# A change to a kernel

A Trainium2 kernel in Tile. Each change is traced through the code before it is run; then its result is given, and at the end why.

## The inputs

From the reference program:

~~~python
kernel_name = 'mk_adj_ffn_d1_adj_256_b60fc5'
~~~

The reference program's inputs, by name, type and shape:

~~~text
x: float32 [4096, 256]
adj: float32 [4096, 4096]
L0_gnn_neigh_W: float32 [256, 256]
L0_gnn_lin_W: float32 [256, 512]
L0_ffn_ln1_w: float32 [256]
L0_ffn_ln2_w: float32 [256]
L0_ffn_wq: float32 [256, 256]
L0_ffn_wk: float32 [128, 256]
L0_ffn_wv: float32 [128, 256]
L0_ffn_wo: float32 [256, 256]
L0_ffn_router_w: float32 [8, 256]
L0_ffn_w1: float32 [8, 682, 256]
L0_ffn_w2: float32 [8, 256, 682]
L0_ffn_w3: float32 [8, 682, 256]
~~~

## The kernel

This version passes the check below. Parts that the changes do not touch are left out, as marked.

~~~python
from contextlib import ExitStack
import concourse.bass as bass
import concourse.tile as tile
from concourse import mybir
from concourse.masks import make_identity, make_causal_mask
from concourse._compat import with_exitstack
F32 = mybir.dt.float32
I32 = mybir.dt.int32
SP = mybir.EngineType.SP
AF = mybir.ActivationFunctionType
ALU = mybir.AluOpType
AX = mybir.AxisListType
PSUM = bass.MemoryType.PSUM
P = 128
N = 4096
C = 256
NB = 8
TB = 4
NH, NKV, HD = 4, 2, 64
HEAD_ORDER = (0, 2, 1, 3)
NE = 8
HID = 682
NF = 5
TAIL = HID - NF * P
T0 = 64
ORDER = (3, 0, 4, 1, 5, 2, 6, 7)
# ... lines 27 to 30 left out
GR = 256
SM = 128
NA = -((NE * (GR - 1) - 2 * (N - 512)) // GR)
NW = -((NE * (GR - 1) - 2 * N) // GR)
# ... lines 35 to 37 left out
TURNS = list(range(ALONE)) + [
    g for _, g in sorted(
        ((g - first + 0.5) / (end - first), g)
        for first, end in ((ALONE, NW - LAST), (NW, NG)) for g in range(first, end)
    )
] + list(range(NW - LAST, NW))
PADS = 512 + SM
REG = N + SM
ROW = C + 1 + NE
@with_exitstack
def fast_kernel(
    ctx: ExitStack,
    tc: tile.TileContext,
    x: bass.AP,
    adj: bass.AP,
    neigh_w: bass.AP,
    lin_t: bass.AP,
    wqkv: bass.AP,
    wo_t: bass.AP,
    router_t: bass.AP,
    ln1: bass.AP,
    ln2: bass.AP,
    w13: bass.AP,
    w2: bass.AP,
    cos: bass.AP,
    sin: bass.AP,
    out: bass.AP,
    flag: bass.AP,
):
    nc = tc.nc
    ctx.enter_context(tc.manual_schedule())
    const = ctx.enter_context(tc.tile_pool(name="const", bufs=1))
# ... lines 70 to 73 left out
    nc.gpsimd.affine_select(
        out=tri, in_=tri, pattern=[[1, P]], compare_op=ALU.is_gt, fill=0.0,
        base=0, channel_multiplier=-1,
    )
    ones = const.tile([P, P], F32, name="ones")
    nc.gpsimd.memset(ones, 1.0)
    run = [const.tile([P, NE], F32, name=f"run{b}") for b in range(NB + 1)]
# ... lines 81 to 87 stand in the diff
    half = const.tile([P, TB, 1], F32, name="half")
    nc.gpsimd.memset(half, -0.5)
    experts = const.tile([P, TB, NE], F32, name="experts")
    for e in range(NE):
        nc.gpsimd.memset(experts[:, :, e : e + 1], float(e))
    wo_sb = const.tile([P, 2, C], F32, name="wo_sb")
# ... lines 94 to 121 left out
    def power(dst, src, scale, eps):
        nc.gpsimd.tensor_scalar(dst, src, scale, eps, op0=ALU.mult, op1=ALU.add)
# ... lines 124 to 130 left out
    kvp = kv_scope.enter_context(tc.tile_pool(name="kv", bufs=1))
    kT = [kvp.tile([P, 512], F32, name=f"kT{b}") for b in range(NB)]
    vv = [kvp.tile([P, TB, NKV * HD], F32, name=f"vv{b}") for b in range(NB)]
    def rotated(pool, b, t, hT, pj, ro, r2, cs, sn):
# ... lines 135 to 151 left out
        sq = r2.rearrange("p h s d -> p h (s d)")
# ... lines 153 to 164 left out
    with (
        tc.tile_pool(name="gw", bufs=1) as gw,
        tc.tile_pool(name="adjs", bufs=4) as adjs,
        tc.tile_pool(name="gx", bufs=2) as gx,
        tc.tile_pool(name="g_acc", bufs=4, space=PSUM) as p_acc,
        tc.tile_pool(name="g_tr", bufs=2, space=PSUM) as p_tr,
        tc.tile_pool(name="g_pj", bufs=2, space=PSUM) as p_pj,
    ):
# ... lines 173 to 221 left out
                tr = p_tr.tile([P, 2, 2, P], F32, tag="tr", name="tr")
# ... lines 223 to 236 left out
        inputs, turned = {}, {}
        def normed_x(b):
            stats(gx, b)
            power(rstd[b], mv[b][:, :, 1:2], 1.0, EPS_LN)
            inputs[b] = gx.tile([P, TB, C], F32, tag="f", name=f"f_{b}")
# ... lines 242 to 244 left out
        def turned_x(b):
            turned[b] = gx.tile([P, 2, 512], F32, tag="fT", name=f"fT_{b}")
# ... lines 247 to 282 left out
        def qkv(b):
            made = {}
            def norm():
# ... lines 286 to 292 left out
            def turn():
                made["hT"] = gx.tile([P, 2, 512], F32, tag="fT", name=f"hT_{b}")
                transposed(made["h0"], made["hT"], ln1_sb)
            def rotate(t):
                pj = p_pj.tile([P, 512], F32, tag="pj", name=f"pq_{b}_{t}")
                ro, r2 = (
                    gx.tile([P, 6, 2, HD // 2], F32, tag=tag, name=f"{tag}_{b}_{t}")
                    for tag in ("ro", "r2")
                )
                i = b * TB + t
                rotated(
                    gx, b, t, made["hT"], pj, ro, r2, cos_sb[:, i, None, :], sin_sb[:, i, None, :]
                )
                made[t] = ro
            def turn_heads(t):
                tr = p_tr.tile([P, 2, 2, P], F32, tag="tr", name=f"trq_{b}_{t}")
                heads(b, t, made.pop(t), tr)
            return {
                0: [norm], 1: [turn], 2: [lambda: rotate(0)], 3: [lambda: rotate(1)],
                4: [lambda: turn_heads(0), lambda: rotate(2)],
                5: [lambda: turn_heads(1), lambda: rotate(3)],
                6: [lambda: turn_heads(2), lambda: turn_heads(3)],
# ... lines 315 to 325 left out
        steps = {
# ... lines 327 to 332 left out
        steps[3].append(load_rest)
        aggregate(0, steps)
        for b in range(1, NB):
            aggregate(b, qkv(b - 1))
# ... lines 337 to 347 stand in the diff
        puts = []
        def scores(b, p, s):
            sb, i = divmod(s, TB)
            off = i * P if sb == b else 0
            w = 512 - off
            ps = p_sc.tile([P, 2, 512], F32, tag="sc", name=f"sc_{b}_{p}_{s}")
            for j in range(2):
                hd = slice(j * HD, (j + 1) * HD)
                nc.tensor.matmul(
                    ps[:, j, :w], kT[sb][hd, i * P : (i + 1) * P], qT[b][hd, p, off:],
                    start=True, stop=True,
                )
            pt = sp.tile([P, 2, 512], F32, tag="pt", name=f"pt_{b}_{p}_{s}")
            nc.scalar.activation(pt[:, :, :w], ps[:, :, :w], AF.Exp, scale=HD ** -0.5)
            if sb == b:
                nc.gpsimd.affine_select(
                    out=pt[:, :, 0:P], in_=pt[:, :, 0:P], pattern=[[0, 2], [1, P]],
# ... lines 365 to 389 stand in the diff
            for j in range(2):
                nc.tensor.matmul(
                    den[j * HD : (j + 1) * HD, :], ones[:, 0:HD], total[:, j, :],
                    start=True, stop=True,
# ... lines 394 to 422 stand in the diff
            if b == ORDER[-1]:
                free(put, "first sums", "the tokens of the first groups are others")
# ... lines 425 to 431 stand in the diff
                        tr[:, c, t, :], x2[:, 2 * h + t, c * P : (c + 1) * P], ident
                    )
            for c in range(2):
# ... lines 435 to 437 left out
                    AF.Copy, scale=ln2_sb[:, c : c + 1],
                )
# ... lines 440 to 446 stand in the diff
        def over(v):
            return v.to_broadcast([P, TB, NE])
# ... lines 449 to 455 stand in the diff
                        ps[32 * t : 32 * (t + 1), :], router_sb[:, c, :],
                        qT[b][:, c, t * P : (t + 1) * P],
# ... lines 458 to 469 stand in the diff
            top = small("r_top", b, 1)
            nc.vector.tensor_reduce(top, pr, AX.X, ALU.max)
# ... lines 472 to 474 left out
        def choose(b):
            pr = picks[b][1]
            tot = small("r_tot", b, 1)
            nc.vector.tensor_reduce(tot, pr, AX.X, ALU.add)
            nc.vector.reciprocal(tot, tot)
            nc.vector.tensor_mul(pr, pr, over(tot))
            def best(tag, but=None):
                m = small(f"r_m{tag}", b, 1)
                nc.vector.tensor_reduce(m, pr, AX.X, ALU.max)
                cand = small("r_cand", b)
                nc.vector.tensor_tensor(cand, pr, over(m), op=ALU.is_lt)
                nc.vector.scalar_tensor_tensor(
                    cand, cand, float(2 * NE), experts, op0=ALU.mult, op1=ALU.add
                )
                if but is not None:
                    nc.vector.scalar_tensor_tensor(
                        cand, but, float(4 * NE), cand, op0=ALU.mult, op1=ALU.add
                    )
                i = small("r_i", b, 1)
                nc.vector.tensor_reduce(i, cand, AX.X, ALU.min)
                oh = small(f"r_oh{tag}", b)
                nc.vector.tensor_tensor(oh, experts, over(i), op=ALU.is_equal)
                return m, oh
            m1, oh1 = best("1")
            nc.vector.scalar_tensor_tensor(pr, oh1, -4.0, pr, op0=ALU.mult, op1=ALU.add)
            m2, oh2 = best("2", oh1)
            den = small("r_den", b, 1)
            nc.vector.scalar_tensor_tensor(den, m1, 1e-9, m2, op0=ALU.add, op1=ALU.add)
            nc.vector.reciprocal(den, den)
            took = small("r_took", b)
            nc.vector.tensor_add(took, oh1, oh2)
            chosen[b] = oh1, oh2, m1, m2, den, took
        def place(b):
# ... lines 508 to 520 stand in the diff
            for t in range(TB):
                to = run[k + 1] if t == TB - 1 else place[:, t + 1, :]
                nc.vector.tensor_add(to, place[:, t, :], counts[:, 1, t, :])
            nc.vector.tensor_add(place, place, counts[:, 0])
            slots = ax.tile([P, 2, TB, 1], I32, tag="r_slots", name=f"slots_{b}")
            for i, oh in ((0, oh1), (1, oh2)):
                at = small("r_at", b)
                nc.vector.tensor_mul(at, oh, place)
                sl = small(f"r_sl{i}", b, 1)
                nc.vector.tensor_reduce(sl, at, AX.X, ALU.add)
# ... lines 531 to 534 left out
            nc.vector.tensor_mul(row[:, :, C + 1 : ROW], oh1, over(den))
            chosen[b] = slots
        def scaled(b, t):
            row = flats[b]
            x2 = row[:, t, 0:C]
            nc.gpsimd.tensor_scalar(x2, x2, picks[b][0][:, t], None, op0=ALU.mult)
            nc.gpsimd.iota(
                row[:, t, C : C + 1].bitcast(I32), pattern=[[0, 1]],
                base=b * 512 + t * P, channel_multiplier=1,
            )
# ... lines 545 to 548 left out
        gap = ax.tile([P, 1], F32, name="gap", bufs=1)
        def scatter(b, t, k):
            nc.gpsimd.memset(gap, 0.0)
            put = nc.gpsimd.indirect_dma_start(
                out=lists[:, :],
                out_offset=bass.IndirectOffsetOnAxis(ap=chosen[b][:, k, t, :], axis=0),
                in_=flats[b][:, t, :], in_offset=None,
            )
            free(put, "rows", "no two rows have the same place")
            join(put, "rows")
            if b == ORDER[-1]:
                free(put, "first reads", "the rows of the first groups are others")
# ... lines 561 to 583 stand in the diff
            def scales():
                stats(ax, b)
                var = mv[b][:, :, 1:2]
                power(rstd[b], var, 1.0, EPS_LN)
                power(both[b], var, *BOTH)
            def norm():
                made["h0"] = ax.tile([P, TB, ROW], F32, tag="row", name="h0_l")
                for t in range(TB):
# ... lines 592 to 598 stand in the diff
                            tr[:, c, t, :], made["h0"][:, 2 * h + t, c * P : (c + 1) * P], ident
                        )
                for c in range(2):
                    nc.scalar.activation(
                        made["hT"][:, c, h * 2 * P : (h + 1) * 2 * P],
                        tr[:, c].rearrange("p t i -> p (t i)"),
                        AF.Copy, scale=ln1_sb[:, c : c + 1],
# ... lines 606 to 640 stand in the diff
                qk2 = ax.tile([1, 2, 2], F32, tag="qk2", name="qk2", bufs=1)
                nc.vector.tensor_mul(
                    qk2, top[:, 0:4].rearrange("o (p j) -> o p j", j=2),
                    top[:, None, 4:6].to_broadcast([1, 2, 2]),
                )
                most = ax.tile([1, 1], F32, tag="most", name="most", bufs=1)
                nc.vector.tensor_reduce(most, qk2.rearrange("o p j -> o (p j)"), AX.X, ALU.max)
                nc.vector.tensor_scalar(most, most, 64.0 * LIMIT * LIMIT, None, op0=ALU.is_le)
# ... lines 649 to 663 stand in the diff
                t, pattern=[[step, n]], base=first, channel_multiplier=0,
                allow_small_or_imprecise_dtypes=True,
            )
            return t
        limits = {size: step_iota(f"limits{size}", N // size, 0, size) for size in (GR, SM)}
        groups = step_iota("groups", NG - NW, 0, 1)
        starts = {size: step_iota(f"starts{size}", NG - NW, 0, size) for size in (GR, SM)}
        base = eg.tile([P, NE + 1], F32, name="base")
        nc.gpsimd.iota(
            base, pattern=[[REG, NE + 1]], base=0, channel_multiplier=0,
            allow_small_or_imprecise_dtypes=True,
        )
        table = eg.tile([P, 2, NG], I32, name="table")
        pads_at = eg.tile([P, NE], I32, name="pads_at")
        mine = eg.tile([P, NG, NE], F32, name="mine")
        def make_table(b, whole, g0, n):
            size = GR if whole else SM
            most = N // size
            k = f"{g0}"
            left = eg.tile([P, NE], F32, tag="left", name="left" + k)
            nc.vector.tensor_sub(left, run[b], base[:, 0:NE])
            if whole:
                nc.vector.tensor_scalar(left, left, float(1 - size), None, op0=ALU.add)
            more = eg.tile([P, NE, most], F32, tag="more", name="more" + k)
            nc.vector.tensor_tensor(
                more, left[:, :, None].to_broadcast([P, NE, most]),
                limits[size][:, None, :].to_broadcast([P, NE, most]), op=ALU.is_gt,
            )
            ng = eg.tile([P, NE, 1], F32, tag="ng", name="ng" + k)
            nc.vector.tensor_reduce(ng, more, AX.X, ALU.add)
            ngf = ng.rearrange("p e o -> p (e o)")
            ends = eg.tile([P, NE], F32, tag="ends", name="ends" + k)
            nc.vector.tensor_tensor_scan(
                ends, ones[:, 0:NE], ngf, 0.0, op0=ALU.mult, op1=ALU.add
            )
            past = eg.tile([P, n, NE], F32, tag="past", name="past" + k)
            nc.vector.tensor_tensor(
                past, ends[:, None, :].to_broadcast([P, n, NE]),
                groups[:, 0:n, None].to_broadcast([P, n, NE]), op=ALU.is_le,
            )
            skip = eg.tile([P, NE], F32, tag="skip", name="skip" + k)
            nc.vector.tensor_sub(skip, base[:, 1 : NE + 1], base[:, 0:NE])
            nc.vector.scalar_tensor_tensor(
                skip, ngf, float(-size), skip, op0=ALU.mult, op1=ALU.add
            )
            which = eg.tile([P, n, 1], F32, tag="which", name="which" + k)
            nc.vector.tensor_reduce(which, past, AX.X, ALU.add)
            skips = eg.tile([P, n, NE], F32, tag="skips", name="skips" + k)
            nc.vector.tensor_mul(skips, past, skip[:, None, :].to_broadcast([P, n, NE]))
            first = eg.tile([P, n, 1], F32, tag="first", name="first" + k)
            nc.vector.tensor_reduce(first, skips, AX.X, ALU.add)
            ff = first.rearrange("p g o -> p (g o)")
            nc.vector.scalar_tensor_tensor(
                ff, ff, base[:, 0:1], starts[size][:, 0:n], op0=ALU.add, op1=ALU.add
            )
            nc.vector.tensor_scalar_min(ff, ff, float(NE * REG))
# ... lines 720 to 726 left out
            nc.vector.tensor_scalar(
                own[:, :, 0:1], past[:, :, 0:1], -1.0, 1.0, op0=ALU.mult, op1=ALU.add
            )
            if whole:
                nc.vector.tensor_scalar_min(ends, ends, float(n))
                nc.vector.tensor_sub(left[:, 1:NE], ends[:, 1:NE], ends[:, 0 : NE - 1])
                nc.vector.tensor_copy(left[:, 0:1], ends[:, 0:1])
                nc.vector.scalar_tensor_tensor(
                    base[:, 0:NE], left, float(size), base[:, 0:NE], op0=ALU.mult, op1=ALU.add
                )
        def entry(t, most):
            return nc.values_load(
                t, engines=[SP], min_val=0, max_val=most,
                skip_runtime_bounds_check_because="the lists are as long as the tokens are many",
            )
        def write_pads(b):
            nc.vector.tensor_copy(pads_at, run[b])
# ... lines 744 to 750 stand in the diff
        tails = [eg.tile([P, GR], F32, name=f"tail{n}") for n in range(2)]
        for t in tails:
            nc.gpsimd.memset(t, 0.0)
        at13 = (qT_all[:, 0 : 2 * W13], qT_all[:, 2 * W13 : 4 * W13], res_all[:, 0 : 2 * W13])
        W2 = (NF + 1) * C
# ... lines 756 to 761 left out
        w2s = [a.rearrange("p (k c) -> p k c", k=NF + 1) for a in at2]
        rows, hidden_of, inputs_of, expert_of = {}, {}, {}, {}
        def halves(i):
            return HALF if i < NW else 1
        def load13(k):
            i = TURNS[k]
            expert_of[i] = entry(table[0:1, 1, i : i + 1], NE - 1)
            nc.sync.dma_start(
                w13s[k % 3], w13[bass.ds(expert_of[i], 1)].rearrange("o p c w -> p (o c) w")
            )
        def load2(k):
            i = TURNS[k]
            nc.sync.dma_start(
                w2s[k % 3],
                w2[bass.ds(expert_of.pop(i), 1)].rearrange("o p k c -> p (o k) c"),
            )
        def load_rows(k):
            i = TURNS[k]
            n = halves(i)
            at = entry(table[0:1, 0, i : i + 1], NE * REG - (GR if i < NW else 0))
            r = ex.tile([P, HALF, ROW], F32, tag="rows", name=f"rows_{i}", bufs=5)
            get = nc.sync.dma_start(
                r[:, 0:n, :], lists[bass.ds(at, n * P), :].rearrange("(h p) c -> p h c", p=P)
            )
            if i < NA:
                free(get, "late writes", "the rows of the first groups are whole by then")
                join(get, "first reads")
            rows[i] = r
# ... lines 790 to 796 stand in the diff
                        tr[:, c, h, :], rows[i][:, h, c * P : (c + 1) * P], ident
                    )
            xT = ex.tile([P, 2, n * P], F32, tag="xT", name=f"xT_{i}")
# ... lines 800 to 805 left out
        def hidden(k, step=None):
            i = TURNS[k]
            n = halves(i) * P
            w13_sb, xT = w13s[k % 3], inputs_of.pop(i)
            hT = ex.tile([P, NF, n], F32, tag="hT", name=f"hT_{i}")
            for q in range(0, NF + 1, 2):
                ps = p_sc.tile([P, 2, 2, GR], F32, tag="sc", name=f"h_{i}_{q}")[:, :, :, 0:n]
                for m in range(2 * q, min(2 * q + 4, 2 * NF + 1)):
                    for c in range(2):
                        nc.tensor.matmul(
                            ps[:, m % 2, m // 2 - q, :], w13_sb[:, c, m * P : (m + 1) * P],
                            xT[:, c, :], start=(c == 0), stop=(c == 1),
                        )
                both = 2 if q + 1 < NF else 1
                si = ax.tile([P, 2, n], F32, tag="rden", name=f"si_{i}_{q}")
                nc.scalar.activation(si[:, 0:both, :], ps[:, 0, 0:both, :], AF.Silu)
                nc.vector.tensor_mul(
                    hT[:, q : q + both, :], si[:, 0:both, :], ps[:, 1, 0:both, :]
                )
                if step and q < NF - 1:
                    step()
            nc.scalar.activation(si[T0 : T0 + TAIL, 1, :], ps[0:TAIL, 0, 1, :], AF.Silu)
            tail = tails[k % 2][:, 0:n]
            nc.vector.tensor_mul(
                tail[T0 : T0 + TAIL, :], si[T0 : T0 + TAIL, 1, :], ps[T0 : T0 + TAIL, 0, 1, :]
            )
            hidden_of[i] = (hT, tail)
        def combine(k):
# ... lines 834 to 836 left out
            hT, tail = hidden_of.pop(i)
            r = rows.pop(i)
            pick = ex.tile([P, n, NE], F32, tag="pick", name=f"pick_{i}")
            nc.vector.tensor_mul(
                pick, r[:, 0:n, C + 1 : ROW], mine[:, i : i + 1, :].to_broadcast([P, n, NE])
# ... lines 842 to 852 stand in the diff
                for q in range(NF + 1):
                    nc.tensor.matmul(
                        ps[h if last else 0][:, h, :],
                        hT[:, q, cols] if q < NF else tail[:, cols],
                        w2_sb[:, q, :], start=(q == 0), stop=(q == NF),
                    )
            for h in range(0 if last else n):
                products(h)
            for h in range(n):
                if last:
                    products(h)
                nc.vector.tensor_scalar(
                    y[:, h, :], ps[h if last else 0][:, h, :], gt[:, h], None, op0=ALU.mult
                )
                nc.gpsimd.memset(gap, 0.0)
                put = nc.gpsimd.indirect_dma_start(
                    out=(acc_dram if k < NG - LAST else out)[:, :],
                    out_offset=bass.IndirectOffsetOnAxis(
                        ap=r[:, h, C : C + 1].bitcast(I32), axis=0
                    ),
                    in_=y[:, h, :], in_offset=None, compute_op=ALU.add,
# ... lines 874 to 878 left out
                if i < NA:
                    free(put, "last x", "the tokens of the first groups are others")
                    join(put, "first sums")
        def begin_experts():
            make_table(NB - 1, True, 0, NA)
            write_pads(NB - 1)
            for i in range(4):
                load_rows(i)
# ... lines 887 to 921 stand in the diff
        prepare(0)
        for k in range(NG):
            if k + 2 < NG:
# ... lines 925 to 932 left out
            if k == NG - LAST:
                nc.sync.dma_start(out, acc_dram[0:N, :])
# ... lines 935 to 941 left out
def general_kernel(
    ctx: ExitStack,
    tc: tile.TileContext,
    x: bass.AP,
    adj: bass.AP,
    neigh_w: bass.AP,
    lin_t: bass.AP,
    wqkv: bass.AP,
    wo_t: bass.AP,
    router_t: bass.AP,
    ln1: bass.AP,
    ln2: bass.AP,
    w13: bass.AP,
    w2: bass.AP,
    cos: bass.AP,
    sin: bass.AP,
    out: bass.AP,
):
    nc = tc.nc
    const = ctx.enter_context(tc.tile_pool(name="z_const", bufs=1))
# ... lines 962 to 972 left out
    wo_sb = const.tile([P, 2, C], F32, name="z_wo_sb")
# ... lines 974 to 995 left out
    def rms_scale(pool, src, b):
        ss = pool.tile([P, TB], F32, tag="ss", name=f"z_ss_{b}")
        for t in range(TB):
            sq = pool.tile([P, C], F32, tag="sq", name=f"z_sq_{b}_{t}")
# ... lines 1000 to 1006 left out
    kvp = kv_scope.enter_context(tc.tile_pool(name="z_kv", bufs=1))
    kT = [kvp.tile([P, 512], F32, name=f"z_kT{b}") for b in range(NB)]
    vv = [kvp.tile([P, TB, NKV * HD], F32, name=f"z_vv{b}") for b in range(NB)]
    with (
        tc.tile_pool(name="z_gw", bufs=1) as gw,
        tc.tile_pool(name="z_adjs", bufs=4) as adjs,
        tc.tile_pool(name="z_gx", bufs=2) as gx,
        tc.tile_pool(name="z_g_acc", bufs=4, space=PSUM) as p_acc,
        tc.tile_pool(name="z_g_tr", bufs=2, space=PSUM) as p_tr,
        tc.tile_pool(name="z_g_pj", bufs=2, space=PSUM) as p_pj,
    ):
# ... lines 1018 to 1050 left out
                tr = p_tr.tile([P, 2, 2, P], F32, tag="tr", name="z_tr")
# ... lines 1052 to 1102 left out
        def qkv(b):
# ... lines 1104 to 1112 left out
            hT = gx.tile([P, 2, 512], F32, tag="fT", name=f"z_hT_{b}")
# ... lines 1114 to 1138 left out
                tr = p_tr.tile([P, 2, 2, P], F32, tag="tr", name=f"z_trq_{b}_{t}")
# ... lines 1140 to 1152 left out
    with (
        tc.tile_pool(name="z_sp", bufs=4) as sp,
        tc.tile_pool(name="z_ax", bufs=2) as ax,
        tc.tile_pool(name="z_a_sc", bufs=3, space=PSUM) as p_sc,
        tc.tile_pool(name="z_a_tr", bufs=2, space=PSUM) as p_tr,
        tc.tile_pool(name="z_a_av", bufs=2, space=PSUM) as p_av,
        tc.tile_pool(name="z_a_ms", bufs=1, space=PSUM) as p_ms,
    ):
        probs, dens, avs, ys, flats = {}, {}, {}, {}, {}
        n_copies = [0]
        def scores(t, p):
            b, tt = divmod(t, TB)
            if p == 0:
                dens[t] = ax.tile([P, NH], F32, tag="den", name=f"z_den_{t}", bufs=3)
            s_sb = [sp.tile([P, N], F32, tag="s", name=f"z_s_{t}_{p}_{j}") for j in range(2)]
            mx = [ax.tile([P, NB + 2], F32, tag=f"mx{j}", name=f"z_mx_{t}_{p}_{j}") for j in range(2)]
            n = 0
            for sb in range(b + 1):
                w = 512 if sb < b else (tt + 1) * P
                pss = []
                for j in range(2):
                    ps = p_sc.tile([P, 512], F32, tag="sc", name=f"z_sc_{t}_{p}_{j}_{sb}")
                    hd = slice(j * HD, (j + 1) * HD)
                    nc.tensor.matmul(
                        ps[:, :w], qT[b][hd, p, tt * P : (tt + 1) * P], kT[sb][hd, :w],
                        start=True, stop=True,
                    )
                    pss.append(ps)
                whole = w if sb < b else w - P
                for j in range(2):
                    if whole:
                        nc.vector.tensor_scalar(
                            s_sb[j][:, sb * 512 : sb * 512 + whole], pss[j][:, :whole],
                            HD ** -0.5, None, op0=ALU.mult, op1=ALU.max,
                            accum_out=mx[j][:, n : n + 1],
                        )
                    if sb == b:
                        diag = s_sb[j][:, t * P : (t + 1) * P]
                        nc.vector.scalar_tensor_tensor(
                            diag, pss[j][:, whole:w], HD ** -0.5, mask,
                            op0=ALU.mult, op1=ALU.add,
                        )
                        m = n + bool(whole)
                        nc.vector.tensor_reduce(mx[j][:, m : m + 1], diag, AX.X, ALU.max)
                n += bool(whole)
            for j in range(2):
                neg = ax.tile([P, 1], F32, tag=f"neg{j}", name=f"z_neg_{t}_{p}_{j}")
                nc.vector.tensor_reduce(neg, mx[j][:, : n + 1], AX.X, ALU.max, negate=True)
                h = p + 2 * j
                nc.scalar.activation(
                    s_sb[j][:, : (t + 1) * P], s_sb[j][:, : (t + 1) * P], AF.Exp,
                    bias=neg, accum_out=dens[t][:, h : h + 1],
                )
            probs[t, p] = s_sb
        def values(t, p):
# ... lines 1208 to 1213 left out
            def transposes(u):
                j, sb = u
                k = TB if sb < b else tt + 1
                tr = p_tr.tile([P, TB, P], F32, tag="tr", name=f"z_trp_{t}_{p}_{j}_{sb}")
# ... lines 1218 to 1220 left out
                pt = ax.tile([P, TB, P], F32, tag="pt", name=f"z_pt_{t}_{p}_{j}_{sb}", bufs=3)
# ... lines 1222 to 1227 left out
            def products(u):
                j, sb = u
                pt = pts.pop(u)
# ... lines 1231 to 1242 left out
            if p == 1:
                if tt == 0:
                    ys[b] = ax.tile([P, TB, NH, HD], F32, tag="y", name=f"z_y_{b}", bufs=1)
                rden = ax.tile([P, NH, 1], F32, tag="rden", name=f"z_rden_{t}")
# ... lines 1247 to 1250 left out
        def project(b):
            y = ys.pop(b).rearrange("p t h d -> p t (h d)")
            x2 = ax.tile([P, TB, C], F32, tag="x2", name=f"z_x2_{b}", bufs=1)
            for t in range(TB):
                layernorm(x2[:, t, :], b, t)
            for h in range(2):
                tr = p_tr.tile([P, 2, 2, P], F32, tag="tr", name=f"z_try_{b}_{h}")
                for t in range(2):
                    for c in range(2):
                        nc.tensor.transpose(
                            tr[:, t, c, :], y[:, 2 * h + t, c * P : (c + 1) * P], ident
                        )
                yT = ax.tile([P, 2, 2, P], F32, tag="pt", name=f"z_yT_{b}_{h}", bufs=3)
                nc.scalar.copy(yT, tr)
                ps = p_ms.tile([P, 2, C], F32, tag="ms", name=f"z_po_{b}_{h}")
                for t in range(2):
                    for c in range(2):
                        nc.tensor.matmul(
                            ps[:, t, :], yT[:, t, c, :], wo_sb[:, c, :],
                            start=(c == 0), stop=(c == 1),
                        )
                nc.vector.tensor_add(
                    x2[:, 2 * h : 2 * h + 2, :], x2[:, 2 * h : 2 * h + 2, :], ps
                )
            nc.gpsimd.tensor_add(res[b], res[b], x2)
            ri = rms_scale(ax, x2, b)
            for t in range(TB):
                nc.gpsimd.tensor_scalar(
                    x2[:, t, :], x2[:, t, :], ri[:, t : t + 1], None, op0=ALU.mult
                )
            flats[b] = x2
        def route(b):
            x2 = flats.pop(b)
            flatT = qT[b]
            for h in range(2):
                tr = p_tr.tile([P, 2, 2, P], F32, tag="tr", name=f"z_trf_{b}_{h}")
# ... lines 1287 to 1297 left out
            lg = p_ms.tile([P, TB, NE], F32, tag="ms", name=f"z_lg_{b}")
# ... lines 1299 to 1304 left out
            def small(tag, n=NE):
                return ax.tile([P, TB, n], F32, tag=tag, name=f"z_{tag}_{b}", bufs=1)
# ... lines 1307 to 1341 left out
        later = {}
# ... lines 1343 to 1356 left out
    with (
        tc.tile_pool(name="z_ew", bufs=2) as ew,
        tc.tile_pool(name="z_ex", bufs=2) as ex,
        tc.tile_pool(name="z_e_h", bufs=6, space=PSUM) as p_h,
        tc.tile_pool(name="z_e_y", bufs=2, space=PSUM) as p_y,
    ):
# ... lines 1363 to 1369 left out
        def hidden(e, b):
            w13_sb = weights[e][0]
            hT = ex.tile([P, NF + 1, 512], F32, tag="hT", name=f"z_hT_{e}_{b}")
            def product(m):
                ps = p_h.tile([P, 512], F32, tag="h", name=f"z_h_{e}_{b}_{m}")
# ... lines 1375 to 1393 left out
        def combine(e, b, hT):
            w2_sb = weights[e][1]
            for h in range(2):
                ps = p_y.tile([P, 2, C], F32, tag="y", name=f"z_ye_{e}_{b}_{h}")
# ... lines 1398 to 1414 left out
        before = None
        for e in range(NE):
            for b in range(NB):
                if b == 1 and e + 1 < NE:
                    load(e + 1)
                hT = hidden(e, b)
                if before is not None:
                    combine(*before)
                before = (e, b, hT)
# ... lines 1424 to 1438 left out
def _layout(i):
# ... lines 1440 to 1449 left out
    last = 2 * NF * P
# ... lines 1451 to 1494 left out
~~~

## The check

Each version is built for the chip and then run in the instruction-level simulator with its race detector on. The run must end, and the outputs must be finite and agree with the reference within bounds. A version can fail by a data race, a semaphore race, a deadlock, NaN or inf, wrong values, a read of memory that it has not written, or a refusal by the build. The simulator fills memory that was never written with NaN and refuses most reads of bytes that still belong to an earlier tile. Tile gives a tile its slot at its first write; tiles of one tag take their slots in the order in which the code first writes them, while other ready work may be reordered; a deadlock over slots is found when the kernel is built. The race detector takes semaphore waits and drains, with what follows from them, as order. Queue order serves between TensorE's matmuls and transposes, except in the row-tile case below; on another engine it does not order a compute instruction's write after an earlier compute instruction's read, whatever the distance. It also counts as data races, when nothing orders them, two engines on one PSUM bank and 32-partition quadrant, reads included; two matmuls from different row tiles of one tiling mode into one bank and quadrant; and two Pool instructions in which different Q7 cores both read or both write the same 16 partitions, the cores being counted from each operand's start partition. A wait on an engine's compute instruction covers its earlier compute instructions. Most reads of SBUF or PSUM bytes last written under another tensor's name are refused, padding included.

## Change 1, to the kernel above

~~~diff
--- before.py
+++ after.py
@@ -81,7 +81,7 @@
     for e in range(NE):
         nc.gpsimd.memset(run[0][:, e : e + 1], float(e * REG))
     lists = tc.dram_tile([NE * REG + SM, ROW], F32, name="lists")
-    acc_dram = tc.dram_tile([N + PADS, C], F32, name="acc_dram")
+    acc_dram = tc.dram_tile([N + SM, C], F32, name="acc_dram")
     acc_blocks = acc_dram[0:N, :].rearrange("(b t p) c -> b p t c", t=TB, p=P)
     norms = const.tile([P, 6], F32, name="norms")
     nc.gpsimd.memset(norms, 0.0)
@@ -337,11 +337,10 @@
     with (
         tc.tile_pool(name="eg", bufs=1) as eg,
         tc.tile_pool(name="ex", bufs=2) as ex,
-        tc.tile_pool(name="sp", bufs=6) as sp,
+        tc.tile_pool(name="sp", bufs=9) as sp,
         tc.tile_pool(name="ax", bufs=2) as ax,
-        tc.tile_pool(name="a_sc", bufs=2, space=PSUM) as p_sc,
-        tc.tile_pool(name="a_y", bufs=2, space=PSUM) as p_y,
-        tc.tile_pool(name="a_tr", bufs=1, space=PSUM) as p_tr,
+        tc.tile_pool(name="a_sc", bufs=3, space=PSUM) as p_sc,
+        tc.tile_pool(name="a_y", bufs=1, space=PSUM) as p_y,
         tc.tile_pool(name="a_ms", bufs=1, space=PSUM) as p_ms,
     ):
         probs, sums, accs, ys, flats, chosen, squares, picks = ({} for _ in range(8))
@@ -365,25 +364,33 @@
                     compare_op=ALU.is_ge, fill=0.0, base=0, channel_multiplier=-1,
                 )
             probs[b, p, s] = pt
+        def totals(b, p, s):
+            off = max(s - TB * b, 0) * P
+            pt = probs[b, p, s]
+            if s == 0:
+                sums[b, p] = ax.tile([P, 2, 512], F32, tag="sum", name=f"sum_{b}_{p}")
+                if b == 0:
+                    nc.vector.tensor_copy(sums[b, p], pt)
+                return
+            before = probs[b, p, 0] if s == 1 and b else sums[b, p]
+            nc.vector.tensor_add(
+                sums[b, p][:, :, off:], before[:, :, off:], pt[:, :, : 512 - off]
+            )
         def values(b, p, s):
             sb, i = divmod(s, TB)
             off = i * P if sb == b else 0
-            w = 512 - off
             pt = probs.pop((b, p, s))
             if s == 0:
                 accs[b, p] = p_y.tile([P, 512], F32, tag="y", name=f"ya_{b}_{p}")
-                sums[b, p] = ax.tile([P, 2, 512], F32, tag="sum", name=f"sum_{b}_{p}")
-                nc.vector.tensor_copy(sums[b, p], pt)
-            else:
-                nc.vector.tensor_add(
-                    sums[b, p][:, :, off:], sums[b, p][:, :, off:], pt[:, :, :w]
-                )
             for j in range(2):
                 hd = slice(j * HD, (j + 1) * HD)
                 nc.tensor.matmul(
-                    accs[b, p][hd, off:], vv[sb][:, i, hd], pt[:, j, :w],
+                    accs[b, p][hd, off:], vv[sb][:, i, hd], pt[:, j, : 512 - off],
                     start=(s == 0), stop=(s == TB * b + TB - 1),
                 )
+        def unload(b, p):
+            ys[b, p] = ax.tile([P, 512], F32, tag=f"yT{p}", name=f"yT_{b}_{p}")
+            nc.scalar.copy(ys[b, p], accs.pop((b, p)))
         def normalize(b, p):
             den = p_ms.tile([P, 512], F32, tag="ms", name=f"dn_{b}_{p}")
             total = sums.pop((b, p))
@@ -394,29 +401,22 @@
                 )
             rden = ax.tile([P, 512], F32, tag="rden", name=f"rden_{b}_{p}")
             nc.vector.reciprocal(rden, den)
-            yT = ax.tile([P, 512], F32, tag=f"yT{p}", name=f"yT_{b}_{p}")
-            nc.vector.tensor_mul(yT, accs.pop((b, p)), rden)
-            ys[b, p] = yT
+            nc.vector.tensor_mul(ys[b, p], ys[b, p], rden)
         def inputs(b):
             row = ax.tile([P, TB, ROW], F32, tag="row", name=f"row_{b}")
             for t in range(TB):
                 normed(row[:, t, 0:C], b, t, rstd[b][:, t])
             flats[b] = row
-        def project(b):
-            yT = [ys.pop((b, p)) for p in range(2)]
-            x2 = flats[b][:, :, 0:C]
-            for h, pool, tag in ((0, p_ms, "ms"), (1, p_tr, "tr")):
-                ps = pool.tile([P, 2, C], F32, tag=tag, name=f"po_{b}_{h}")
-                for t in range(2):
-                    for c in range(2):
-                        nc.tensor.matmul(
-                            ps[:, t, :], yT[c][:, (2 * h + t) * P : (2 * h + t + 1) * P],
-                            wo_sb[:, c, :],
-                            start=(c == 0), stop=(c == 1),
-                        )
-                nc.vector.tensor_add(
-                    x2[:, 2 * h : 2 * h + 2, :], x2[:, 2 * h : 2 * h + 2, :], ps
-                )
+        def project(b, h):
+            x2 = flats[b][:, 2 * h : 2 * h + 2, 0:C]
+            ps = p_ms.tile([P, 2, C], F32, tag="ms", name=f"po_{b}_{h}")
+            for t in range(2):
+                for c in range(2):
+                    nc.tensor.matmul(
+                        ps[:, t, :], ys[b, c][:, (2 * h + t) * P : (2 * h + t + 1) * P],
+                        wo_sb[:, c, :], start=(c == 0), stop=(c == 1),
+                    )
+            nc.vector.tensor_add(x2, x2, ps)
         def residual(b):
             nc.gpsimd.tensor_add(res[b], res[b], flats[b][:, :, 0:C])
             put = nc.sync.dma_start(acc_blocks[b], res[b])
@@ -425,7 +425,7 @@
                 join(put, "last x")
         def turn(b, h):
             x2 = flats[b][:, :, 0:C]
-            tr = p_tr.tile([P, 2, 2, P], F32, tag="tr", name=f"trf_{b}_{h}")
+            tr = p_ms.tile([P, 2, 2, P], F32, tag="ms", name=f"trf_{b}_{h}")
             for t in range(2):
                 for c in range(2):
                     nc.tensor.transpose(
@@ -440,7 +440,7 @@
             if h == 0:
                 squares[b] = ax.tile([P, TB, 1], F32, tag="ss", name=f"ss_{b}")
             for t in range(2 * h, 2 * h + 2):
-                sq = ax.tile([P, C], F32, tag="sq", name=f"sq_{b}_{t}")
+                sq = ax.tile([P, C], F32, tag="sq", name=f"sq_{b}_{t}", bufs=1)
                 nc.scalar.activation(sq, x2[:, t, :], AF.Square, accum_out=squares[b][:, t])
         def small(tag, b, n=NE):
             return ax.tile([P, TB, n], F32, tag=tag, name=f"{tag}_{b}")
@@ -449,7 +449,7 @@
         def logits(b):
             ri = small("ri", b, 1)
             power(ri, squares.pop(b), 1.0 / C, EPS_RMS)
-            ps = p_tr.tile([P, P], F32, tag="tr", name=f"lgT_{b}")
+            ps = p_ms.tile([P, P], F32, tag="ms", name=f"lgT_{b}")
             for c in range(2):
                 for t in range(TB):
                     nc.tensor.matmul(
@@ -458,12 +458,12 @@
                         start=(c == 0), stop=(c == 1), skip_group_check=True,
                         tile_position=(0, 32 * t),
                     )
-            lgT = ax.tile([P, P], F32, tag="lgT", name=f"lgs_{b}")
+            lgT = ax.tile([P, P], F32, tag="lgT", name=f"lgs_{b}", bufs=1)
             nc.scalar.copy(lgT, ps)
             picks[b] = ri, lgT
         def weigh(b):
             ri, lgT = picks[b]
-            lg = p_tr.tile([P, TB, 32], F32, tag="tr", name=f"lg_{b}")
+            lg = p_ms.tile([P, TB, 32], F32, tag="ms", name=f"lg_{b}")
             nc.tensor.transpose(lg.rearrange("p t e -> p (t e)"), lgT, ident)
             pr = small("r_p", b)
             nc.vector.tensor_mul(pr, lg[:, :, 0:NE], over(ri))
@@ -508,13 +508,13 @@
             row = flats[b]
             oh1, oh2, m1, m2, den, took = chosen.pop(b)
             k = ORDER.index(b)
-            pl = p_tr.tile([P, 2, TB, NE], F32, tag="tr", name=f"pl_{b}")
+            pl = p_ms.tile([P, 2, TB, NE], F32, tag="ms", name=f"pl_{b}")
             for i, w in ((0, tri), (1, ones)):
                 nc.tensor.matmul(
                     pl[:, i].rearrange("p t e -> p (t e)"), w,
                     took.rearrange("p t e -> p (t e)"), start=True, stop=True,
                 )
-            counts = ax.tile([P, 2, TB, NE], F32, tag="r_counts", name=f"counts_{b}")
+            counts = ax.tile([P, 2, TB, NE], F32, tag="r_counts", name=f"counts_{b}", bufs=1)
             nc.vector.tensor_copy(counts, pl)
             place = small("r_place", b)
             nc.vector.tensor_copy(place[:, 0, :], run[k])
@@ -561,23 +561,21 @@
                 join(put, "late writes")
         def after(b):
             return [
-                [lambda: inputs(b)],
-                [lambda: normalize(b, 1)],
-                [],
-                [],
-                [lambda: project(b)],
+                [None, lambda: inputs(b)],
+                [lambda: project(b, 0)],
+                [lambda: project(b, 1)],
                 [lambda: turn(b, 0)],
                 [lambda: turn(b, 1), lambda: residual(b)],
                 [lambda: logits(b)],
                 [lambda: weigh(b)],
-                [lambda: choose(b), lambda: scaled(b, 0)],
-                [lambda: scaled(b, 1)],
+                [None, lambda: choose(b), lambda: scaled(b, 0)],
+                [None, lambda: scaled(b, 1)],
                 [lambda: place(b), lambda: scaled(b, 2)],
-                [lambda: scaled(b, 3), lambda: scatter(b, 0, 0)],
-                [lambda: scatter(b, 0, 1), lambda: scatter(b, 1, 0)],
-                [lambda: scatter(b, 1, 1), lambda: scatter(b, 2, 0)],
-                [lambda: scatter(b, 2, 1), lambda: scatter(b, 3, 0)],
-                [lambda: scatter(b, 3, 1)],
+                [None, lambda: scaled(b, 3), lambda: scatter(b, 0, 0)],
+                [None, lambda: scatter(b, 0, 1), lambda: scatter(b, 1, 0)],
+                [None, lambda: scatter(b, 1, 1), lambda: scatter(b, 2, 0)],
+                [None, lambda: scatter(b, 2, 1), lambda: scatter(b, 3, 0)],
+                [None, lambda: scatter(b, 3, 1)],
             ]
         def last_qkv():
             b, made = NB - 1, {}
@@ -592,7 +590,7 @@
                     normed(made["h0"][:, t, 0:C], b, t, both[b][:, t])
                 made["hT"] = qT[b]
             def turned(h):
-                tr = p_tr.tile([P, 2, 2, P], F32, tag="tr", name=f"tr_l{h}")
+                tr = p_ms.tile([P, 2, 2, P], F32, tag="ms", name=f"tr_l{h}")
                 for t in range(2):
                     for c in range(2):
                         nc.tensor.transpose(
@@ -606,35 +604,35 @@
                     )
             def rotate(t):
                 pj = p_ms.tile([P, 512], F32, tag="ms", name=f"pq_l{t}")
+                room = ex.tile([P, NF, GR], F32, tag="hT", name=f"ro_l{t}")
                 ro, r2 = (
-                    ax.tile([P, 512], F32, tag=tag, name=f"{tag}_l{t}")[:, 0:384].rearrange(
+                    room.rearrange("p k i -> p (k i)")[:, k : k + 384].rearrange(
                         "p (h s d) -> p h s d", s=2, d=HD // 2
                     )
-                    for tag in ("yT0", "yT1")
+                    for k in (0, 384)
                 )
                 rotated(ax, b, t, made["hT"], pj, ro, r2, cos_l[:, t, None, :], sin_l[:, t, None, :])
                 made[t] = ro
             def turn_heads(t):
-                tr = p_tr.tile([P, 2, 2, P], F32, tag="tr", name=f"trq_l{t}")
+                tr = p_ms.tile([P, 2, 2, P], F32, tag="ms", name=f"trq_l{t}")
                 heads(b, t, made.pop(t), tr)
             return [
-                [scales], [norm], [lambda: turned(0)], [lambda: turned(1)],
-                [lambda: rotate(0)],
-                [lambda: turn_heads(0), lambda: rotate(1)],
-                [lambda: turn_heads(1), lambda: rotate(2)],
-                [lambda: turn_heads(2), lambda: rotate(3)],
-                [lambda: turn_heads(3)],
+                [None, scales], [None, norm], [lambda: turned(0)], [lambda: turned(1)],
+                [lambda: rotate(0)], [lambda: rotate(1)],
+                [lambda: turn_heads(0)], [lambda: rotate(2)],
+                [lambda: turn_heads(1)], [lambda: rotate(3)],
+                [lambda: turn_heads(2)], [lambda: turn_heads(3)],
                 *guard(),
             ]
         def guard():
             six = {}
             def first():
-                tn = p_tr.tile([P, 2, 2, P], F32, tag="tr", name="tn")
+                tn = p_ms.tile([P, 2, 2, P], F32, tag="ms", name="tn")
                 nc.tensor.transpose(tn[0:6, 0, 0, :], norms, ident)
                 six["top"] = ax.tile([6, 1], F32, tag="top", name="top", bufs=1)
                 nc.vector.tensor_reduce(six["top"], tn[0:6, 0, 0, :], AX.X, ALU.max)
             def second():
-                tn = p_tr.tile([P, 2, 2, P], F32, tag="tr", name="tn2")
+                tn = p_ms.tile([P, 2, 2, P], F32, tag="ms", name="tn2")
                 nc.tensor.transpose(tn[0:1, 0, 0, 0:6], six["top"], ident[0:6, 0:6])
                 top = ax.tile([1, 6], F32, tag="six", name="six", bufs=1)
                 nc.vector.tensor_copy(top, tn[0:1, 0, 0, 0:6])
@@ -649,15 +647,12 @@
                 nc.vector.tensor_copy(flag, most)
             return [first], [second]
         HALF = GR // P
-        pad = eg.tile([P, PADS // P, ROW], F32, name="pad")
+        pad = eg.tile([P, ROW], F32, name="pad")
         nc.gpsimd.memset(pad, 0.0)
         nc.gpsimd.iota(
-            pad[:, :, C : C + 1].bitcast(I32), pattern=[[1, PADS // P], [0, 1]], base=N,
-            channel_multiplier=PADS // P,
+            pad[:, C : C + 1].bitcast(I32), pattern=[[0, 1]], base=N, channel_multiplier=1
         )
-        nc.sync.dma_start(
-            lists[NE * REG :, :].rearrange("(p k) c -> p k c", p=P), pad[:, 0:1, :]
-        )
+        nc.sync.dma_start(lists[NE * REG :, :], pad)
         def step_iota(name, n, first, step):
             t = eg.tile([P, n], F32, name=name)
             nc.gpsimd.iota(
@@ -744,7 +739,8 @@
             for e in range(NE):
                 at = entry(pads_at[0:1, e : e + 1], e * REG + N - 512)
                 put = nc.sync.dma_start(
-                    lists[bass.ds(at, PADS), :].rearrange("(p k) c -> p k c", p=P), pad
+                    lists[bass.ds(at, PADS), :].rearrange("(k p) c -> p k c", p=P),
+                    pad[:, None, :].to_broadcast([P, PADS // P, ROW]),
                 )
                 free(put, "first reads", "the rows of the first groups come before the list's end")
                 join(put, "late writes")
@@ -790,7 +786,7 @@
         def prepare(k):
             i = TURNS[k]
             n = halves(i)
-            tr = p_tr.tile([P, 2, n, P], F32, tag="tr", name=f"tx_{i}")
+            tr = p_ms.tile([P, 2, n, P], F32, tag="ms", name=f"tx_{i}")
             for h in range(n):
                 for c in range(2):
                     nc.tensor.transpose(
@@ -842,11 +838,11 @@
             )
             gt = ex.tile([P, n, 1], F32, tag="gt", name=f"gt_{i}")
             nc.vector.tensor_reduce(gt, pick, AX.X, ALU.add)
-            y = ex.tile([P, HALF, C], F32, tag="y", name=f"y_{i}")
+            y = ax.tile([P, HALF, C], F32, tag="yT1", name=f"y_{i}")
             last = k == NG - 1
             ps = [
-                p_y.tile([P, HALF, C], F32, tag="y", name=f"ye_{i}_{h}")
-                for h in range(n if last else 1)
+                pool.tile([P, HALF, C], F32, tag=tag, name=f"ye_{i}_{tag}")
+                for pool, tag in ((p_y, "y"), (p_ms, "ms"))[: n if last else 1]
             ]
             def products(h):
                 cols = slice(h * P, (h + 1) * P)
@@ -887,35 +883,49 @@
             for i in range(2):
                 load13(i)
                 load2(i)
-        pairs = [
-            (b, p, s) for b in ORDER for p in range(2) for s in range(0, TB * b + TB, 2)
-        ]
-        later = {}
+        runs = [(b, p, s) for b in ORDER for p in range(2) for s in range(0, TB * b + TB, TB)]
+        later, taken = {}, set()
         def at(n, steps):
-            for k, fs in enumerate(steps):
-                later.setdefault(n + k, []).extend(fs)
-        at(0, last_qkv())
-        for i in range(2):
-            scores(pairs[0][0], 0, i)
-        for n, (b, p, s) in enumerate(pairs):
-            if n + 1 < len(pairs):
-                for i in range(2):
-                    scores(*pairs[n + 1][:2], pairs[n + 1][2] + i)
-            for i in range(2):
-                values(b, p, s + i)
-            if s + 2 == TB * b + TB:
-                if p == 0:
-                    at(n + 1, [[lambda b=b: normalize(b, 0)]])
-                elif b != ORDER[-1]:
-                    at(n, after(b))
-                    if b == ORDER[-2]:
-                        at(n + len(after(b)), [[begin_experts]])
+            for fs in steps:
+                if fs[0] is None:
+                    fs = fs[1:]
+                else:
+                    while n in taken:
+                        n += 1
+                    taken.add(n)
+                later.setdefault(n, []).extend(fs)
+                n += 1
+            return n
+        def place_for_steps(n):
             for f in later.pop(n, []):
                 f()
-        rest = after(ORDER[-1]) + [
+        ends = {}
+        for n, (b, p, s) in enumerate(runs[:-1]):
+            if s == TB * b:
+                ends[b, p] = at(2 * n + 2, [[lambda b=b, p=p: normalize(b, p)]])
+                taken.add(ends[b, p])
+        at(0, last_qkv())
+        for b in ORDER[:-1]:
+            end = at(ends[b, 1] + 1, after(b))
+        at(end, [[None, begin_experts]])
+        for i in range(TB):
+            scores(*runs[0][:2], i)
+        for n, (b, p, s) in enumerate(runs):
+            for i in range(TB):
+                totals(b, p, s + i)
+            if n + 1 < len(runs):
+                for i in range(TB):
+                    scores(*runs[n + 1][:2], runs[n + 1][2] + i)
+            place_for_steps(2 * n)
+            for i in range(TB):
+                values(b, p, s + i)
+            if s == TB * b:
+                unload(b, p)
+            place_for_steps(2 * n + 1)
+        rest = [[lambda: normalize(ORDER[-1], 1)]] + after(ORDER[-1]) + [
             [lambda: make_table(NB, True, NA, NW - NA)], [lambda: make_table(NB, False, NW, NG - NW)],
         ]
-        rest = iter([fs for fs in rest if fs])
+        rest = iter([fs for fs in ([f for f in fs if f] for fs in rest) if fs])
         def step():
             for f in next(rest, []):
                 f()
~~~

### Trace

1. Hunks in order.
 - `acc_dram` shrinks to N+SM = 4224 rows.
 - Pools: `sp` 6→9, `a_sc` 2→3, `a_y` 2→1, `a_tr` removed, `a_ms` stays 1.
 - Softmax sums move to `totals`; `unload` copies `accs` to `ys` (tags yT0, yT1).
 - `normalize` scales `ys` in place; `project` is split by h. All former "tr" tiles take tag "ms".
 - `sq`, `lgT`, `counts` get bufs=1.
 - `after` and `last_qkv` use a leading `None`; the rotate scratch moves to `ex` tag "hT".
 - `pad` becomes [P, ROW] with index N+p; `write_pads` broadcasts it.
 - Expert `y` moves to `ax` "yT1"; `combine` takes its second PSUM tile from `p_ms`.
 - The driver becomes runs of four with `taken`.

2. PSUM space. `sc` is [P,2,512] fp32, two banks, so 3×2 + 1 + 1 = 8 banks. Every "ms" tile holds at most 512 fp32, one bank. This fits exactly.

3. SBUF: `sp` adds 3×4096 = 12288 bytes. `pad` saves about 4240, `ex` "y" 4096, `sq` 1024, `lgT` 512, `counts` 256. Growth is about 2.1 KB; the total cannot be formed from the printed lines.

4. `totals`. For b=3, s=0 only names the sum; s=1 takes `before = probs[b, p, 0]`, off=0, and writes all 512 columns; s=12..15 use off 0,128,256,384. For b=0, s=0 copies the whole pt, and s=1 uses `sums` because `s == 1 and b` is false. `probs.pop` sits in `values`, traced after `totals` of the same run. Every column is written before it is read.

5. Can `sp` or `sc` deadlock? While `scores` of run n+1 is traced, run n's four pt are live and four more are added: 8 of 9. Run n-1's `values` already stands earlier on TensorE. Each sc tile is released by its own Exp, traced before the next scores call. No cycle.

6. One `accs` slot: `unload` follows the last `values` of (b,p), whose last run starts at s = TB*b. The next pair's first `values` comes a run later. The ScalarE copy waits for the matmuls, and the next matmul waits for the copy.

7. Schedule by numbers. Last runs for (b,p): (3,·) 3,7; (0,·) 8,9; (4,·) 14,19; (1,·) 21,23; (5,·) 29,35; (2,·) 38,41; (6,·) 48,55; (7,0) 63. `normalize` goes to 2n+2: 8,16,18,20,30,40,44,48,60,72,78,84,98,112,128. `at` returns the place after, which is also reserved.
 `last_qkv`: scales 0, norm 1, turned 2 and 3, rotate 4 and 5, heads 6, rotate 7, skipping 8 and 9, heads 10, rotate 11, heads 12 and 13, guard 14 and 15.
 `after(3)`: inputs 18, project 22 and 23, place 32, last scatter 37. `after(0)`: inputs 22, project 28 and 29, place 39, last 44. `after(4)`: 42, project 43 and 46, place 55, last 60. `after(1)`: 50, 53 and 54, place 62, last 67. `after(5)`: 74, 75 and 76, place 86, last 91. `after(2)`: 86, 87 and 88, place 95, last 100. `after(6)`: 114, 115 and 116, place 123, last 128. `begin_experts` is at 129, below the last place 143. Nothing is dropped, and `run[k]` is made in ORDER.

8. Slots against that schedule. "row" (2): row_0 at 22 takes h0_l's, read last at 3; row_4 at 42 needs row_3, done at 37; row_1 at 50 needs row_0, done at 44; row_5 at 74 needs row_4, done at 60; row_2 at 86 needs 67; row_6 at 114 needs 91. "sum" (2): sums(0,0) in run 8 follows normalize at 8; sums(0,1) in run 9 follows 16; sums(4,0) in run 10 follows 18. "yT0": unload(4,0) in run 14 follows project(3,1) at 23; unload(5,0) in run 29 follows project(4,1) at 46. All releases come earlier in the program.

9. Does the single "ms" slot tangle? `normalize`, `project`, `logits`, `weigh`, `place`, and guard's two steps each write the tile and read it within one call. `turn`'s and `turned`'s ScalarE copies stand in the same call. `heads` and the rest of `prepare` are left out in part; their tile is handed to or made by that call. Slot reuse carries a wait, so a new TensorE write does not meet a reader in that bank.

10. Rotate scratch: `room` is 1280 floats; 0:384 and 384:768 are disjoint. With two slots, rotate(2) at 7 follows heads(0) at 6, and rotate(3) at 11 follows heads(1) at 10.

11. Pads. `pattern=[[0, 1]]`, multiplier 1 gives N+p, at most 4223, inside 4224 rows. Placing rows `(k p)` makes index N + (offset mod 128), so any 128 consecutive pad rows are distinct. The Trainium skill's DMA page says repeated destination indices within one indirect accumulate lose additions; here none repeat. Whole groups contain no pads (`float(1 - size)`), so pads appear only in one-half groups. The last LAST turns are whole groups, so `out` receives no index past N. The step-0 dimension is on the source, which that page permits. The initialisation of the tail rows of `acc_dram`, if any, is left out.

12. `combine`. The last turn is NW-1, so n=2: ps[0] in "y", ps[1] in "ms". Otherwise only ps[0] exists and all products precede the reads. `y_0` and `y_1` in "yT1" follow ys(6,1) and ys(7,1); with two steps per `hidden`, project(7,1), entry 3 of `rest`, is traced in hidden(1), before combine(1). The loop's call lines are partly left out.

13. `rest` now has 18 entries against 17. Both counts end in the fifth group; the second table moves one step later. `make_table` for NA onward is still in that group.

14. No fault is found. The riskiest new access is the expert `y` in the slot that held ys(7,1), closed by project preceding combine(1); next is the pad indices in 4224 rows, closed by `channel_multiplier=1`. Remaining risk is the SBUF total and unprinted loop lines. The forecast is a pass.

Verdict before the run: it passes the check (chance of passing: 77 in 100).

### Result

The version passed the check. It also gave the right result on a Trainium2 chip.

## Why change 1 passed

A near version deadlocked:

~~~text
DeadlockException: Deadlock detected!
Tile sum_5_0_4192 (needed by I-4193, InstTensorTensor from kernel.py::376) is waiting for a slot of tag 'sum' of pool 'ax' (bufs=2); all of that tag's slots are held by sum_1_0_3976, sum_1_1_4071.
Tile dn_1_0_4264 (needed by I-4265, InstMatmult from kernel.py::398) is waiting for a slot of tag 'ms' of pool 'a_ms' (bufs=1); all of that tag's slots are held by lg_4_4216.
If the tiles on a line above must be live at the same time, raise bufs= for their tag or give some of them another tag.
  line 1504, in kernel: with _tile.TileContext(nc) as tc:
~~~

From that version to this one:

~~~diff
--- before.py
+++ after.py
@@ -563,7 +563,4 @@
             return [
                 [None, lambda: inputs(b)],
-                [lambda: normalize(b, 1)],
-                [None],
-                [None],
                 [lambda: project(b, 0)],
                 [lambda: project(b, 1)],
@@ -903,5 +900,13 @@
             for f in later.pop(n, []):
                 f()
+        ends = {}
+        for n, (b, p, s) in enumerate(runs[:-1]):
+            if s == TB * b:
+                ends[b, p] = at(2 * n + 2, [[lambda b=b, p=p: normalize(b, p)]])
+                taken.add(ends[b, p])
         at(0, last_qkv())
+        for b in ORDER[:-1]:
+            end = at(ends[b, 1] + 1, after(b))
+        at(end, [[None, begin_experts]])
         for i in range(TB):
             scores(*runs[0][:2], i)
@@ -917,14 +922,6 @@
             if s == TB * b:
                 unload(b, p)
-                if p == 0:
-                    at(2 * n + 2, [[lambda b=b: normalize(b, 0)]])
-                elif b != ORDER[-1]:
-                    end = at(2 * n + 1, after(b))
-                    if b == ORDER[-2]:
-                        at(end, [[None, begin_experts]])
             place_for_steps(2 * n + 1)
-        for n in sorted(later):
-            place_for_steps(n)
-        rest = after(ORDER[-1]) + [
+        rest = [[lambda: normalize(ORDER[-1], 1)]] + after(ORDER[-1]) + [
             [lambda: make_table(NB, True, NA, NW - NA)], [lambda: make_table(NB, False, NW, NG - NW)],
         ]
~~~

The tightest resource is the two-slot `sum` tag, together with the single `ms` bank. By the code, `sums[5, 0]` is first written in `totals` of run 24. It needs the slot of `sums[1, 0]`, which only `normalize(1, 0)` frees. Here that step sits at place 44, in run 22, before run 24 starts at place 48. The lines that keep it so run before any `after(b)` is placed: `ends[b, p] = at(2 * n + 2, [[lambda b=b, p=p: normalize(b, p)]])` and `taken.add(ends[b, p])`. Later steps without a leading `None` must then move past the reserved places.

In the near version `at(2 * n + 2, [[lambda b=b: normalize(b, 0)]])` ran only at the unload, after earlier `after(b)` steps had taken places, and `normalize(b, 1)` was one step of `after(b)`. The message's ids show the result: `sum_5_0_4192`, then `lg_4_4216`, then `dn_1_0_4264`. The VectorE write of `sum_5_0` waits for a slot held by `sum_1_0` or `sum_1_1`. `dn_1_0` waits for the bank held by `lg_4`. Likely the `tensor_mul` that reads `lg_4` stands behind the blocked add on VectorE, which closes the ring; the message does not name it.

The deciding rule, from the message: a tile's first write waits until a slot of its tag is released. That release must not lie behind the waiting write.

The trace in hindsight. The forecast was right. Steps 7 and 8 decided it: the recounted normalize places 8 to 128 stand, and each sum slot is freed before its reuse. Step 8 checked only the first three reuses of `sum` by number; the one that broke nearby, `sums(5,0)` in run 24 after place 44, fell under "All releases come earlier in the program", which is true. Steps 3, 11 and 12 leaned on left-out lines (the SBUF total, the tail rows of `acc_dram`, the loop calls); the pass shows that the space sufficed and that those lines broke nothing in the check.

To carry over. Under `tc.manual_schedule()`, when queued steps share few places and a one-slot PSUM tag, list for each reuse of a small tag the place of the step that frees it and the place of the new first write; placing the freeing step first, at a place ahead of that write and before other steps have claimed places, keeps the release from lying behind the waiting write.
